# Final stage of the sixteen-head sandwich kernel: how the output generator of batch 6 is driven inside `last_part`

A Trainium2 kernel in Tile, reviewed for correctness before it was run.

## The reference

~~~python
import numpy as np
import jax
import jax.numpy as jnp
def _softmax(x, axis=-1):
    return jax.nn.softmax(x, axis=axis)
def _gelu(x):
    return jax.nn.gelu(x, approximate=True)
def _silu(x):
    return jax.nn.silu(x)
def _sigmoid(x):
    return jax.nn.sigmoid(x)
def _layernorm(x, axis=-1, eps=1e-05):
    m = jnp.mean(x, axis=axis, keepdims=True)
    v = jnp.var(x, axis=axis, keepdims=True)
    return (x - m) / jnp.sqrt(v + eps)
def _scatter_add(tgt, idx, src, axis=0):
    return tgt.at[idx].add(src)
def _segment_sum(src, seg, n):
    return jax.ops.segment_sum(src, seg, n)
kernel_name = 'mk_sandwich_d1_jaxref_r8_52352d'
def setup_inputs(seed: int=0):
    np.random.seed(seed)
    _w = jnp.asarray
    def _L0_attn_setup():
        import jax, jax.numpy as jnp
        import numpy as np
        import math
        B, T, E = (2, 256, 256)
        G, QPG, D = (4, 4, 128)
        def sinusoidal_pe(t, d, dtype):
            pos = jnp.arange(t, dtype=jnp.float32)[:, None]
            i = jnp.arange(0, d, 2, dtype=jnp.float32)
            inv_freq = jnp.exp(-(jnp.log(10000.0) * i / d))
            ang = pos * inv_freq
            pe = jnp.zeros((t, d), dtype=jnp.float32)
            pe = pe.at[:, 0::2].set(jnp.sin(ang)).at[:, 1::2].set(jnp.cos(ang))
            return pe.astype(dtype)
        key = jax.random.key(seed)
        ks = jax.random.split(key, 6)
        s = lambda fan_in: 1.0 / math.sqrt(fan_in)
        return {'x': jax.random.normal(ks[0], (B, T, E), dtype=jnp.float32), 'wq': jax.random.uniform(ks[1], (E, G * QPG * D), jnp.float32, -s(E), s(E)), 'bq': jax.random.uniform(ks[2], (G * QPG * D,), jnp.float32, -s(E), s(E)), 'wkv': jax.random.uniform(ks[3], (E, 2 * G * D), jnp.float32, -s(E), s(E)), 'bkv': jax.random.uniform(ks[4], (2 * G * D,), jnp.float32, -s(E), s(E)), 'wo': jax.random.uniform(ks[5], (G * QPG * D, E), jnp.float32, -s(G * QPG * D), s(G * QPG * D))}
    _L0_attn_in = _L0_attn_setup()
    def _L0_ffn_setup():
        import jax, jax.numpy as jnp
        import numpy as np
        H = 256
        F = 176
        E = 64
        TOP_K = 6
        CAP = 64
        SCALE = 1.0
        F_SH = 2 * F
        B, S = (1, 256)
        key = jax.random.key(seed)
        ks = jax.random.split(key, 8)
        s = 0.02
        return {'hidden_states': jax.random.normal(ks[0], (B, S, H), jnp.float32), 'gate_w': jax.random.normal(ks[1], (E, H), jnp.float32) * s, 'w_gate': jax.random.normal(ks[2], (E, H, F), jnp.float32) * s, 'w_up': jax.random.normal(ks[3], (E, H, F), jnp.float32) * s, 'w_down': jax.random.normal(ks[4], (E, F, H), jnp.float32) * s, 'sh_gate': jax.random.normal(ks[5], (F_SH, H), jnp.float32) * s, 'sh_up': jax.random.normal(ks[6], (F_SH, H), jnp.float32) * s, 'sh_down': jax.random.normal(ks[7], (H, F_SH), jnp.float32) * s}
    _L0_ffn_in = _L0_ffn_setup()
    _d = {'L0_attn_x': _L0_attn_in['x'], 'L0_attn_wq': _L0_attn_in['wq'], 'L0_attn_bq': _L0_attn_in['bq'], 'L0_attn_wkv': _L0_attn_in['wkv'], 'L0_attn_bkv': _L0_attn_in['bkv'], 'L0_attn_wo': _L0_attn_in['wo'], 'L0_ffn_gate_w': _L0_ffn_in['gate_w'], 'L0_ffn_w_gate': _L0_ffn_in['w_gate'], 'L0_ffn_w_up': _L0_ffn_in['w_up'], 'L0_ffn_w_down': _L0_ffn_in['w_down'], 'L0_ffn_sh_gate': _L0_ffn_in['sh_gate'], 'L0_ffn_sh_up': _L0_ffn_in['sh_up'], 'L0_ffn_sh_down': _L0_ffn_in['sh_down']}
    _x0 = _d['L0_attn_x']
    _d['L0_attn_x'] = jax.random.normal(jax.random.fold_in(jax.random.key(seed), 1), (8, 512, 256), dtype=_x0.dtype)
    del _x0
    return _d
def reference(L0_attn_x, L0_attn_wq, L0_attn_bq, L0_attn_wkv, L0_attn_bkv, L0_attn_wo, L0_ffn_gate_w, L0_ffn_w_gate, L0_ffn_w_up, L0_ffn_w_down, L0_ffn_sh_gate, L0_ffn_sh_up, L0_ffn_sh_down):
    def _L0_attn_ref(x, wq, bq, wkv, bkv, wo):
        import jax, jax.numpy as jnp
        import numpy as np
        import math
        B, T, E = (2, 256, 256)
        G, QPG, D = (4, 4, 128)
        def sinusoidal_pe(t, d, dtype):
            pos = jnp.arange(t, dtype=jnp.float32)[:, None]
            i = jnp.arange(0, d, 2, dtype=jnp.float32)
            inv_freq = jnp.exp(-(jnp.log(10000.0) * i / d))
            ang = pos * inv_freq
            pe = jnp.zeros((t, d), dtype=jnp.float32)
            pe = pe.at[:, 0::2].set(jnp.sin(ang)).at[:, 1::2].set(jnp.cos(ang))
            return pe.astype(dtype)
        b, t, e = x.shape
        q = (x @ wq + bq).reshape(b, t, G, QPG, D).transpose(0, 2, 3, 1, 4)
        kv = (x @ wkv + bkv).reshape(b, t, G, 1, 2 * D).transpose(0, 2, 3, 1, 4)
        k, v = (kv[..., :D], kv[..., D:])
        pe = sinusoidal_pe(t, D, x.dtype)
        q = q + pe
        k = k + pe
        scores = jnp.einsum('bgqtd,bgksd->bgqts', q, k) / math.sqrt(D)
        causal = jnp.tril(jnp.ones((t, t), dtype=bool))
        scores = jnp.where(causal, scores, -jnp.inf)
        probs = jax.nn.softmax(scores, axis=-1)
        out = jnp.einsum('bgqts,bgksd->btgqd', probs, v).reshape(b, t, G * QPG * D)
        return out @ wo
    def _L0_ffn_ref(hidden_states, gate_w, w_gate, w_up, w_down, sh_gate, sh_up, sh_down):
        import jax, jax.numpy as jnp
        import numpy as np
        H = 256
        F = 176
        E = 64
        TOP_K = 6
        CAP = 64
        SCALE = 1.0
        F_SH = 2 * F
        B, S = (1, 256)
        b, s, _ = hidden_states.shape
        x = hidden_states.reshape(-1, H)
        T = x.shape[0]
        logits = x.astype(jnp.float32) @ gate_w.astype(jnp.float32).T
        scores = jax.nn.softmax(logits, axis=-1)
        topk_w, topk_idx = jax.lax.top_k(scores, TOP_K)
        topk_w = topk_w * SCALE
        eid = topk_idx.reshape(-1)
        x_exp = jnp.repeat(x, TOP_K, axis=0)
        order = jnp.argsort(eid)
        eid_s = eid[order]
        counts = jnp.bincount(eid, length=E)
        starts = jnp.cumsum(counts) - counts
        pos = jnp.arange(T * TOP_K) - starts[eid_s]
        valid = pos < CAP
        pos_c = jnp.where(valid, pos, CAP)
        buf = jnp.zeros((E, CAP + 1, H), x.dtype).at[eid_s, pos_c].set(x_exp[order])
        g = jax.nn.silu(jnp.einsum('ech,ehf->ecf', buf, w_gate))
        u = jnp.einsum('ech,ehf->ecf', buf, w_up)
        d = jnp.einsum('ecf,efh->ech', g * u, w_down)
        out_s = jnp.where(valid[:, None], d[eid_s, pos_c], 0.0)
        out_exp = jnp.zeros_like(out_s).at[order].set(out_s)
        y = jnp.einsum('tkh,tk->th', out_exp.reshape(T, TOP_K, H), topk_w)
        y = y.astype(x.dtype).reshape(b, s, H)
        gs = jax.nn.silu(hidden_states @ sh_gate.T)
        us = hidden_states @ sh_up.T
        y = y + gs * us @ sh_down.T
        return y
    x = L0_attn_x
    x = x + _layernorm(_L0_attn_ref(_layernorm(x, axis=-1), L0_attn_wq, L0_attn_bq, L0_attn_wkv, L0_attn_bkv, L0_attn_wo), axis=-1)
    x = x + _layernorm(_L0_ffn_ref(_layernorm(x, axis=-1), L0_ffn_gate_w, L0_ffn_w_gate, L0_ffn_w_up, L0_ffn_w_down, L0_ffn_sh_gate, L0_ffn_sh_up, L0_ffn_sh_down), axis=-1)
    return x
_drawn_inputs = setup_inputs
def setup_inputs(seed=0):
    import zlib
    import numpy as np
    out = dict(_drawn_inputs(seed))
    spreads = {}
    factors = {'L0_attn_bq': 2.822,
     'L0_ffn_gate_w': 3.506,
     'L0_ffn_w_gate': 2.861,
     'L0_ffn_w_up': 2.748,
     'L0_ffn_w_down': 2.758}
    for name, (base, spread) in spreads.items():
        noise = np.random.default_rng([zlib.crc32(name.encode()), seed]).standard_normal(out[name].shape)
        drawn = base * np.exp(spread * noise) if base else spread * noise
        out[name] = jnp.asarray(drawn.astype(out[name].dtype))
    for name, factor in factors.items():
        out[name] = (out[name] * factor).astype(out[name].dtype)
    return out
~~~

## The kernel before

This version produced NaN or inf:

~~~text
output 0 (8, 512, 256): relative error nan (under 2e-2 is asked for); farthest at (6, 0, 0): nan for 0.3806452751159668; 131072 of 1048576 elements are not finite
~~~

Parts that the change does not touch are left out, as marked.

~~~python
import itertools
import math
from contextlib import ExitStack
import concourse.bass as bass
import concourse.tile as tile
from concourse import mybir
from concourse._compat import with_exitstack
from concourse.bass import ds, ts
from concourse.masks import make_identity
F32 = mybir.dt.float32
U32 = mybir.dt.uint32
I32 = mybir.dt.int32
BF16 = mybir.dt.bfloat16
AF = mybir.ActivationFunctionType
ALU = mybir.AluOpType
AX = mybir.AxisListType
P = 128
B, T, E = 8, 512, 256
NT = B * T
NI = T // P
BS = 32
AT = [0, 4, 7, 9]
NB = AT[-1] + 1
NC = E // P
G, QPG, D = 4, 4, 128
NH = G * QPG
NX, F, TOPK, CAP = 64, 176, 6, 64
FC = F // 2
NM = NX // 2
FSH = 2 * F
SH_CHUNKS = [(0, 128), (128, 128), (256, 96)]
EPS = 1e-5
NEG = -3.0e38
BIG = 3.0e38
ROW = E + NX
EARLY = 5
ET_ROWS = EARLY * T
LROW = ROW + NX
@with_exitstack
def sandwich_kernel(ctx, tc, x, wq, bq_t, wkv, bk_t, bv, wo, gate_wt, w_gate, w_up, w_down,
                    sh_gate_t, sh_up_t, sh_down_t, pe_t, out):
    nc = tc.nc
    PSUM = bass.MemoryType.PSUM
    const = ctx.enter_context(tc.tile_pool(name="const", bufs=1))
    dram = ctx.enter_context(tc.tile_pool(name="dram", bufs=1, space=bass.MemoryType.DRAM))
    small = ctx.enter_context(tc.tile_pool(name="small", bufs=4))
    ps_s = ctx.enter_context(tc.tile_pool(name="ps_s", bufs=3, space=PSUM))
    ps_m = ctx.enter_context(tc.tile_pool(name="ps_m", bufs=3, space=PSUM))
    ps_o = ctx.enter_context(tc.tile_pool(name="ps_o", bufs=1, space=PSUM))
    ex_d = [dram.tile([P, NI, NB * BS], F32, tag=f"ex{n}_d", name=f"ex{n}_d") for n in range(2)]
    x1_d = dram.tile([NT, E], F32, tag="x1_d", name="x1_d")
    xg_d = dram.tile([ET_ROWS + 1, ROW], F32, tag="xg_d", name="xg_d")
    y_d = dram.tile([2 * (ET_ROWS + CAP), E], F32, tag="y_d", name="y_d")
    lxg_d = dram.tile([NT - ET_ROWS, LROW], F32, tag="lxg_d", name="lxg_d")
    ly_d = dram.tile([NT - ET_ROWS, E], F32, tag="ly_d", name="ly_d")
    ident = const.tile([P, P], F32, tag="ident", name="ident")
    make_identity(nc, ident)
    mhalf = const.tile([P, NI], F32, tag="mhalf", name="mhalf")
    nc.gpsimd.memset(mhalf, -0.5)
    def norm_scales(tiles, name):
        n = len(tiles)
        st = small.tile([P, n, 6], F32, tag="st", name=f"st_{name}")
# ... lines 63 to 65 left out
    def scales_of(st, n, name):
        mv = small.tile([P, n, 2], F32, tag="mv", name=f"mv_{name}")
        for i in range(n):
            nc.vector.bn_aggr(mv[:, i, :], st[:, i, :])
        ve = small.tile([P, n], F32, tag="ve", name=f"ve_{name}")
        nc.vector.tensor_scalar_add(ve, mv[:, :, 1], EPS)
        rs = small.tile([P, n], F32, tag="rs", name=f"rs_{name}")
        nc.gpsimd.tensor_tensor(rs, ve, mhalf[:, :n], ALU.pow)
        return mv, rs
    def shifts(mv, rs, name):
        shift = small.tile([P, NI], F32, tag="shift", name=f"shift_{name}")
# ... lines 77 to 90 left out
    def transpose_rows(dst, rows, name):
        for c in range(NC):
            pt = ps_s.tile([P, T], F32, tag="s", name=f"pt_{name}_{c}")
# ... lines 94 to 96 left out
    with ExitStack() as part:
        def pool(name, bufs):
            return part.enter_context(tc.tile_pool(name=name, bufs=bufs))
# ... lines 100 to 103 left out
        ET = mybir.EngineType
        order = ExitStack()
        order.enter_context(tc.manual_schedule(engines={ET.PE, ET.DVE, ET.Activation, ET.Pool, ET.SP}))
        def load(ap, shape, name):
            t = wpool.tile(shape, F32, tag=name, name=name)
            nc.sync.dma_start(out=t, in_=ap)
            return t
        def load_x(b):
            t = p2.tile([P, NI, E], F32, tag="x", name=f"x_{b}")
# ... lines 113 to 125 left out
        sd_sb = wpool.tile([P, len(SH_CHUNKS), E], F32, tag="sd_sb", name="sd_sb")
        for n, (f0, fw) in enumerate(SH_CHUNKS):
            nc.sync.dma_start(out=sd_sb[:fw, n, :], in_=sh_down_t[ds(f0, fw), :])
        mask = wpool.tile([P, T], F32, tag="mask", name="mask")
# ... lines 130 to 132 left out
        identb = wpool.tile([P, P], BF16, tag="identb", name="identb")
        nc.vector.tensor_copy(identb, ident)
        keyrow = wpool.tile([P, T // 2], F32, tag="keyrow", name="keyrow")
# ... lines 136 to 138 left out
        offs = wpool.tile([P, 1], F32, tag="offs", name="offs")
        own = wpool.tile([P, 1], F32, tag="own", name="own")
# ... lines 141 to 144 left out
        ones = wpool.tile([P, P], BF16, tag="ones", name="ones")
        nc.gpsimd.memset(ones, 1.0)
        upto = wpool.tile([P, P], BF16, tag="upto", name="upto")
# ... lines 148 to 150 left out
        places = wpool.tile([P, CAP], F32, tag="places", name="places")
        nc.gpsimd.iota(places, pattern=[[1, CAP]], base=1, channel_multiplier=0,
                       allow_small_or_imprecise_dtypes=True)
        turn = wpool.tile([1, NM], F32, tag="turn", name="turn")
        nc.gpsimd.iota(turn, pattern=[[-1, NM]], base=NM, channel_multiplier=0,
                       allow_small_or_imprecise_dtypes=True)
        def zeros():
            zero = p1.tile([P, ROW], F32, tag="hid", name="zero")
# ... lines 159 to 166 left out
        NK = B * NH
# ... lines 168 to 170 left out
        def prepare(b):
            s = seqs[b] = {"kt": []}
            def rows():
                s["x"] = load_x(b) if b else x_first
            def scales():
                s["scales"] = norm_scales(tiles_of(s["x"]), f"a{b}")
            def normal():
                mv, rs = s.pop("scales")
                s["xn"] = p1.tile([P, NI, E], F32, tag="xn", name=f"xn_{b}")
                for i in range(NI):
                    normalize(s["xn"][:, i, :], s["x"][:, i, :], mv, rs, i)
            def turn():
                s["xnt"] = p2.tile([P, NC, T], F32, tag="xnt", name=f"xnt_{b}")
                transpose_rows(s["xnt"], s["xn"], f"a{b}")
            def keys(g):
                pk = ps_m.tile([P, T], F32, tag="m", name=f"pk_{b}_{g}")
# ... lines 187 to 189 left out
                kt = p2.tile([D, T], F32, tag="kt", name=f"kt_{b}_{g}", bufs=5)
                nc.vector.scalar_tensor_tensor(kt, pk, bk_sb[:, g : g + 1], pe_sb, ALU.add, ALU.add)
                s["kt"].append(kt)
            def values(i):
                if i == 0:
                    s["v"] = p2.tile([P, NI, G * D], F32, tag="v", name=f"v_{b}")
                pv = ps_m.tile([P, G * D], F32, tag="m", name=f"pv_{b}_{i}")
# ... lines 197 to 204 left out
            for g in range(G):
                yield lambda g=g: keys(g)
            for i in range(NI):
                yield lambda i=i: values(i)
        def queries(k):
            b, h = divmod(k, NH)
            pq = ps_m.tile([P, T], F32, tag="m", name=f"pq_{k}")
# ... lines 212 to 214 left out
            qt = p2.tile([D, T], F32, tag="qt", name=f"qt_{k}")
            nc.vector.scalar_tensor_tensor(qt, pq, bq_sb[:, h : h + 1], pe_sb, ALU.add, ALU.add)
            live[k] = {"qt": qt, "e": []}
        def scores(k, i):
            b, h = divmod(k, NH)
            w, l = (i + 1) * P, live[k]
            if i == 0:
                l["least"] = small.tile([P, NI], F32, tag="least", name=f"least_{k}")
                l["total"] = small.tile([P, NI], F32, tag="total", name=f"total_{k}")
            psc = ps_s.tile([P, T], F32, tag="s", name=f"psc_{k}_{i}")
            nc.tensor.matmul(psc[:, :w], lhsT=l["qt"][:, ts(i, P)], rhs=seqs[b]["kt"][h // QPG][:, :w],
                             start=True, stop=True)
            e = p2.tile([P, w], F32, tag=f"e{i}", name=f"e_{k}_{i}")
# ... lines 228 to 233 left out
        def weigh(k):
            l = live[k]
            recip = small.tile([P, NI], F32, tag="recip", name=f"recip_{k}")
            nc.vector.reciprocal(recip, l["total"])
            engine = nc.gpsimd if k < NK - 1 else nc.vector
            for n, e in enumerate(l["e"]):
                engine.tensor_scalar(e, e, recip[:, n : n + 1], 1.0, ALU.mult, ALU.mult)
        def turned(k):
            l = live[k]
            eb = p2.tile([P, NI, NB, BS], F32, tag="eb", name=f"eb_{k}", bufs=1)
# ... lines 244 to 255 left out
            l["et"] = p2.tile([P, NI, NB, BS], F32, tag="et", name=f"et_{k}")
# ... lines 257 to 259 left out
        def turned_at_once(k):
            l = live[k]
            l["et"] = p2.tile([P, NI, NB, BS], F32, tag="et", name=f"et_{k}")
            for j in range(NI):
                pt = ps_s.tile([P, NI, NI, BS], F32, tag="s", name=f"pe_{k}_{j}")
# ... lines 265 to 268 left out
        def mix(k):
            b, h = divmod(k, NH)
            l, g = live[k], h // QPG
            pav = ps_m.tile([P, NI, NI, BS], F32, tag="m", name=f"pav_{k}")
# ... lines 273 to 275 left out
            l["ao"] = p2.tile([D, T], F32, tag="ao", name=f"ao_{k}")
            on_act(l["ao"].rearrange("d (i a t) -> d i a t", i=NI, a=NI), pav.rearrange("d a i t -> d i a t"))
        def project(k):
            b, h = divmod(k, NH)
            if h == 0:
                po[b] = [ps_o.tile([P, 2, E], F32, tag=f"o{n}", name=f"po_{b}_{n}") for n in range(2)]
# ... lines 282 to 293 left out
        def route(b, xg, xt2):
            pg = ps_m.tile([P, NI, NX], F32, tag="m", name=f"pg_{b}")
# ... lines 296 to 299 left out
            most = small.tile([P, NI], F32, tag="most", name=f"most_{b}")
            nc.vector.tensor_reduce(most, pg, AX.X, ALU.max, negate=True)
            sc = p1.tile([P, NI, NX], F32, tag="sc", name=f"sc_{b}")
            total = small.tile([P, NI], F32, tag="gtotal", name=f"gtotal_{b}")
# ... lines 304 to 307 left out
            recip = small.tile([P, NI], F32, tag="grecip", name=f"grecip_{b}")
            nc.vector.reciprocal(recip, total)
            top = small.tile([P, NI, 8], F32, tag="top", name=f"top_{b}")
            left = p1.tile([P, NI, NX], F32, tag="sc", name=f"left_{b}")
# ... lines 312 to 320 left out
            chosen = p1.tile([P, NI, NX], BF16, tag="chosen", name=f"chosen_{b}")
            nc.vector.tensor_scalar(chosen, left, 0.0, None, ALU.is_lt)
            if b >= EARLY:
                yield
                pp = ps_m.tile([P, NI + 1, NX], F32, tag="m", name=f"pp_{b}")
# ... lines 326 to 331 left out
                at = table["places"] = p1.tile([P, NI, NX], F32, tag="sc", name=f"places_{b}")
                nc.vector.tensor_add(at, pp[:, :NI, :], base.unsqueeze(1).to_broadcast([P, NI, NX]))
                nc.vector.tensor_mul(at, at, chosen)
                if b + 1 < B:
                    table["base"] = p1.tile([P, NX], F32, tag="base", name=f"base_{b + 1}", bufs=2)
# ... lines 337 to 343 left out
            pc = ps_m.tile([P, 2, P], F32, tag="m", name=f"pc_{b}")
# ... lines 345 to 347 left out
            if b == 0:
                keys[0] = p2.tile([P, CAP + T // 2], F32, tag="keys", name="keys_0")
# ... lines 350 to 353 left out
            keys[0] = p2.tile([P, CAP + T // 2], F32, tag="keys", name=f"keys_{b + 1}")
            yield
            yield from best(keys[0][:, :CAP], now)
        def tables():
            pm = ps_m.tile([NX, CAP], F32, tag="m", name="pm")
            nc.tensor.matmul(pm, lhsT=ident[:, NX:], rhs=keys[0][:, :CAP], start=True, stop=True)
            both = p1.tile([NX, 2 * CAP], F32, tag="both", name="both")
            nc.vector.tensor_copy(both[:, :CAP], keys[0][:NX, :CAP])
            nc.vector.tensor_copy(both[:, CAP:], pm)
            first = p1.tile([NX, CAP], F32, tag="first", name="first")
# ... lines 364 to 367 left out
            pk = ps_m.tile([P, NM], F32, tag="m", name="pslot")
# ... lines 369 to 371 left out
            none = p1.tile([P, NM], F32, tag="none", name="none")
            nc.vector.tensor_scalar(none, pk, 0.0, own, ALU.is_equal, ALU.mult)
            row = p1.tile([P, NM], F32, tag="row", name="row")
            nc.vector.tensor_scalar(row, pk, 0.0, float(ET_ROWS - NT), ALU.is_equal, ALU.mult)
            nc.vector.tensor_sub(row, row, pk)
            idx = p1.tile([P, NM, 2], U32, tag="idx", name="idx")
# ... lines 378 to 380 left out
        def free_slots():
            first, both = table["first"], p1.tile([NX, 2 * CAP], F32, tag="both", name="taken")
            nc.vector.tensor_scalar(both[:, :CAP], first, 0.0, None, ALU.is_gt)
            taken = p1.tile([NX, 1], F32, tag="taken", name="taken_sum")
            nc.vector.tensor_reduce(taken, both[:, :CAP], AX.X, ALU.add)
            nc.vector.tensor_scalar(both[:, CAP:], ident[:NX, :NX], taken, None, ALU.mult)
            onesf = p1.tile([NX, P], F32, tag="onesf", name="onesf")
            nc.vector.memset(onesf, 1.0)
            room = p1.tile([NX, 1], F32, tag="room", name="room")
            nc.vector.tensor_scalar(room, first[:, CAP - 1 :], 0.0, None, ALU.is_equal)
            yield
            pf = ps_m.tile([P, 2, NX], F32, tag="m", name="pfree")
            nc.tensor.matmul(pf[:, 0, :], lhsT=onesf, rhs=both[:, CAP:], start=True, stop=True)
            nc.tensor.matmul(pf[0:1, 1, :], lhsT=room, rhs=ident[:NX, :NX], start=True, stop=True)
            table["base"] = p1.tile([P, NX], F32, tag="base", name=f"base_{EARLY}", bufs=2)
            nc.vector.tensor_copy(table["base"], pf[:, 0, :])
            any_ = p1.tile([1, NM], F32, tag="any", name="any")
            nc.vector.tensor_reduce(any_, pf[0:1, 1, :].rearrange("o (m k) -> o m k", k=2), AX.X, ALU.max)
            yield
            lst = p1.tile([1, 1 + NM], F32, tag="lst", name="lst")
# ... lines 401 to 409 left out
            work = table["work"] = p1.tile([1, 1 + NM], I32, tag="work", name="work")
# ... lines 411 to 414 left out
        def start_pair(m):
            l = pairs[m] = {"m": m}
            l["gx"] = p3.tile([P, ROW], F32, tag="gx", name=f"gx_{m}", bufs=3)
# ... lines 418 to 420 left out
        def load_gate_up(key):
            l = pairs[key]
            m = l["m"]
            l["wgu"] = p3.tile([P, 2, 2, 2, F], F32, name=f"wgu_{key}", **l.get("wgu_at", {"tag": "wgu"}))
# ... lines 425 to 427 left out
        def load_down(key):
            l = pairs[key]
            m = l["m"]
            l["wd"] = p3.tile([FC, 2, 2, E], F32, name=f"wd_{key}", **l.get("wd_at", {"tag": "wd"}))
            nc.sync.dma_start(out=l["wd"].rearrange("p e c h -> p e (c h)"),
                              in_=w_down[ds(m * 2, 2)].rearrange("e (p c) h -> p e (c h)", p=FC))
        def turn_rows(key):
            l = pairs[key]
            pt = ps_s.tile([P, 2, P], F32, tag="s", name=f"ptx_{key}")
# ... lines 437 to 439 left out
            l["gxt"] = p3.tile([P, 2, P], F32, tag="gxt", name=f"gxt_{key}")
            on_dve(l["gxt"], pt)
            l["gw"] = p3.tile([P, 2], F32, tag="gw", name=f"gw_{key}", bufs=4)
            nc.vector.tensor_copy(l["gw"], l["gx"][:, E + 2 * key : E + 2 * key + 2])
        def gate_up(key):
            l = pairs[key]
            pgu = ps_m.tile([P, 2, F], F32, tag="m", name=f"pgu_{key}")
# ... lines 447 to 450 left out
            l["hid"] = p3.tile([P, F], F32, tag="xhid", name=f"hid_{key}")
# ... lines 452 to 458 left out
        def turn_hidden(key):
            l = pairs[key]
            pt = ps_s.tile([P, 2, P], F32, tag="s", name=f"pth_{key}")
# ... lines 462 to 464 left out
            l["ht"] = p3.tile([FC, 2, P], F32, tag="ht", name=f"ht_{key}")
            on_dve(l["ht"], pt[:FC])
        def down(key):
            l = pairs[key] if key == "late" else pairs.pop(key)
            pd = ps_m.tile([P, E], F32, tag="m", name=f"pd_{key}")
            for c in range(2):
                for e in range(2):
                    nc.tensor.matmul(pd[ts(e, CAP), :], lhsT=l["ht"][:, c, ts(e, CAP)],
                                     rhs=l["wd"][:, e, c, :], start=c == 0, stop=c == 1)
            dd = p3.tile([P, E], F32, tag="dd", name=f"dd_{key}")
            if key == "late":
                l["dd"] = dd
                on_act(dd, pd)
                return
            for e in range(2):
                rows = slice(e * CAP, (e + 1) * CAP)
                nc.scalar.mul(dd[rows, :], pd[rows, :], l["gw"][rows, e : e + 1])
            nc.gpsimd.indirect_dma_start(
                out=y_d[:, :], out_offset=bass.IndirectOffsetOnAxis(ap=table["idx"][:, key, 1:2], axis=0),
                in_=dd, in_offset=None, compute_op=ALU.add)
        def marks(m, scores, places_, name, pool, tag):
            at = small.tile([P, 2, NI, 2], F32, tag="at", name=f"at_{name}")
            for n, t in enumerate((places_, scores)):
                nc.vector.tensor_copy(at[:, n, :, :], t[:, :, ds(m * 2, 2)])
            t = pool.tile([P, 2, NI, 2, CAP], F32, tag=tag, name=f"marks_{name}")
            shape = [P, NI, 2, CAP]
            nc.vector.tensor_tensor(t[:, 0], at[:, 0].unsqueeze(3).to_broadcast(shape),
                                    places.unsqueeze(1).unsqueeze(1).to_broadcast(shape), ALU.is_equal)
            nc.vector.tensor_tensor(t[:, 1], t[:, 0], at[:, 1].unsqueeze(3).to_broadcast(shape), ALU.mult)
            return t[:, 0].rearrange("p i e c -> p i (e c)"), t[:, 1].rearrange("p i e c -> p i (e c)")
        def gather(key, parts):
            pt = ps_s.tile([P, 2, P], F32, tag="s", name=f"ptx_{key}")
            terms = [(xg[:, i, :E].rearrange("s (p c) -> s c p", c=2), mark[:, i, :])
                     for xg, mark in parts for i in range(NI)]
            for c in range(2):
                for n, (rows, mark) in enumerate(terms):
                    nc.tensor.matmul(pt[:, c, :], lhsT=rows[:, c, :], rhs=mark, start=n == 0, stop=n == len(terms) - 1)
            gxt = pairs[key]["gxt"] = p3.tile([P, 2, P], F32, tag="gxt", name=f"gxt_{key}")
            on_dve(gxt, pt)
        def turn_scores(marked, name, pool, tag, bufs=None):
            pt = ps_s.tile([P, T], F32, tag="s", name=f"pgt_{name}")
            for i in range(NI):
                nc.tensor.transpose(pt[:, ts(i, P)], marked[:, i, :], ident)
            gt = pool.tile([P, T], F32, tag=tag, name=f"gt_{name}", bufs=bufs)
            on_act(gt, pt)
            return gt
        def experts():
            yield from tables()
            yield
            yield from free_slots()
            yield
            for m in range(NM + 5):
                if m < NM:
                    start_pair(m)
                for behind_, step in ((5, down), (4, turn_hidden), (3, gate_up), (2, turn_rows),
                                      (1, load_gate_up), (2, load_down)):
                    if 0 <= m - behind_ < NM:
                        step(m - behind_)
                yield
                if 0 <= m - 3 < NM:
                    gate_up_hidden(m - 3)
                if m == NM + 4:
                    pairs["all"] = True
                yield
        def output(b, y, x1):
            mv, rs = norm_scales(tiles_of(y), f"y{b}")
            yield
            shift = shifts(mv, rs, f"y{b}")
            for i in range(NI):
                scale_on_act(y[:, i, :], y[:, i, :], rs, shift, i)
            for i in range(NI):
                nc.gpsimd.tensor_add(x1[:, i, :], x1[:, i, :], y[:, i, :])
            yield
            nc.sync.dma_start(out=rows_of(out, b * T), in_=x1)
            yield
        def finish(b, tags):
            ys = [q.tile([P, NI, E], F32, tag=tag, name=f"y{n}_{b}") for n, (q, tag) in enumerate(tags[:2])]
            for k in range(2):
                nc.sync.dma_start(out=ys[k], in_=rows_of(y_d, k * (ET_ROWS + CAP) + b * T))
            x1 = residual(b, *tags[2])
            yield
            nc.vector.tensor_add(ys[0], ys[0], ys[1])
            yield
            yield from output(b, ys[0], x1)
        def residual(b, q, tag):
            x1 = q.tile([P, NI, E], F32, tag=tag, name=f"x1_{b}")
            nc.sync.dma_start(out=x1, in_=rows_of(x1_d, b * T))
            return x1
        def shared(b, xt2, l, banks="mmmmmm"):
            hid = p1.tile([P, len(SH_CHUNKS), T], F32, tag="hid", name=f"hid_{b}")
            banks = iter(banks)
            for n, (f0, fw) in enumerate(SH_CHUNKS):
                pgu = []
                for w_sb, name in ((sg_sb, "psg"), (su_sb, "psu")):
                    tag = next(banks)
                    pp = {"m": ps_m, "s": ps_s}[tag].tile([P, T], F32, tag=tag, name=f"{name}_{b}_{n}")
                    for c in range(NC):
                        nc.tensor.matmul(pp[:fw, :], lhsT=w_sb[:, c, ds(f0, fw)], rhs=xt2[:, c, :],
                                         start=c == 0, stop=c == NC - 1)
                    pgu.append(pp)
                gs = p2.tile([P, T], F32, tag="gs", name=f"gs_{b}_{n}", bufs=1)
                nc.scalar.activation(gs[:fw, :], pgu[0][:fw, :], AF.Tanh, scale=0.5)
                yield
                nc.vector.scalar_tensor_tensor(gs[:fw, :], gs[:fw, :], 1.0, pgu[0][:fw, :], ALU.add, ALU.mult)
                nc.vector.scalar_tensor_tensor(hid[:fw, n, :], gs[:fw, :], 0.5, pgu[1][:fw, :], ALU.mult, ALU.mult)
                yield
            def products(i, py, first, last):
                for n, (f0, fw) in enumerate(SH_CHUNKS):
                    nc.tensor.matmul(py, lhsT=hid[:fw, n, ts(i, P)], rhs=sd_sb[:fw, n, :], start=first and n == 0,
                                     stop=last and n == len(SH_CHUNKS) - 1, skip_group_check=True)
            if b == B - 1:
                l["py"] = [ps_o.tile([P, 2, E], F32, tag=f"o{n}", name=f"py_{b}_{n}") for n in range(2)]
                for i in range(NI):
                    products(i, l["py"][i // 2][:, i % 2, :], i % 2 == 0, False)
                yield
                return
            y = l["y"] = p1.tile([P, NI, E], F32, tag="y", name=f"y_{b}")
            for n in range(2):
                py = ps_m.tile([P, 2, E], F32, tag="m", name=f"py_{b}_{n}")
                for k in range(2):
                    i = 2 * n + k
                    products(i, py[:, k, :], k == 0, b < EARLY)
                    if b >= EARLY:
                        nc.tensor.matmul(py[:, k, :], lhsT=l["gt"][:, ts(i, P)], rhs=l["dd"], start=False, stop=True,
                                         skip_group_check=True)
                on_act(y[:, ts(n, 2), :], py)
            yield
            nc.sync.dma_start(out=rows_of(y_d, b * T) if b < EARLY else rows_of(ly_d, b * T - ET_ROWS), in_=y)
            yield
        def feed_forward(b):
            xt, sums = seqs[b]["x"], po.pop(b)
            l = {}
            def copies():
                l["o"] = p1.tile([P, NI, E], F32, tag="xn", name=f"o_{b}")
                for n in range(2):
                    nc.scalar.copy(l["o"][:, ts(n, 2), :], sums[n])
            def scales(src, name):
                l["scales"] = norm_scales(tiles_of(src), f"{name}{b}")
            def residual_sums():
                mv, rs = l.pop("scales")
                for i in range(NI):
                    normalize(l["o"][:, i, :], l["o"][:, i, :], mv, rs, i)
                for i in range(NI):
                    nc.gpsimd.tensor_add(xt[:, i, :], xt[:, i, :], l["o"][:, i, :])
            def store():
                nc.sync.dma_start(out=rows_of(x1_d, b * T), in_=xt)
            def rows():
                mv, rs = l.pop("scales")
                l["xg"] = p1.tile([P, NI, ROW], F32, tag="xg", name=f"xg_{b}")
                for i in range(NI):
                    normalize(l["xg"][:, i, :E], xt[:, i, :], mv, rs, i)
            def turn():
                l["xt2"] = p1.tile([P, NC, T], F32, tag="xt2", name=f"xt2_{b}")
                transpose_rows(l["xt2"], l["xg"], f"f{b}")
            def gate():
                l["r"] = route(b, l["xg"], l["xt2"])
                l["f"] = shared(b, l["xt2"], l, "mmssms" if b == B - 2 else "mmmmmm")
                next(l["r"])
            def go(which, n=1):
                return lambda: [next(l[which]) for _ in range(n)]
            steps = {
                "2D": copies, "3B": lambda: scales(l["o"], "o"), "3D": residual_sums,
                "4D": lambda: scales(xt, "f"), "5A": store, "5B": rows,
                "6A": turn, "7A": gate,
                "8D": go("r"), "9D": go("r"),
            }
            if b < B - 2:
                steps |= {"8A": go("f"), "8B": go("f"), "9A": go("f"), "9B": go("f"), "11A": go("f"), "11B": go("f")}
            if b < EARLY:
                return steps | {"10A": go("r"), "10D": go("r", 2),
                                "11D": go("r", 2), "12A": go("f"), "12D": go("r", 2), "13A": go("f"), "13D": go("r", 2)}
            def mark():
                l["marks"] = marks(table["m"], l["xg"][:, :, E:ROW], table["places"], b, p1, "y")
            def gather_rows():
                gather("late", [(l["xg"], l["marks"][0])])
                l["gt"] = turn_scores(l.pop("marks")[1], b, *((p1, "xn") if b == EARLY else (p2, "kt", 5)))
            def begin_output():
                x1 = residual(b, p1, "xn") if b == EARLY else xt
                l["out"] = output(b, l["y"], x1)
                next(l["out"])
            def down_late():
                down("late")
                l["dd"] = pairs["late"]["dd"]
            steps |= {
                "10A": go("r"), "10B": mark, "10D": gather_rows, "11D": lambda: gate_up("late"),
                "12A": lambda: gate_up_hidden("late"), "12B": lambda: turn_hidden("late"), "12D": down_late,
            }
            if b < B - 2:
                return steps | {"13A": go("f"), "13D": lambda: [next(l["f"]), begin_output()],
                                "14B": go("out"), "15A": go("out")}
            steps["shared"], steps["output"] = go("f"), begin_output
            return steps
        def last_part(before, spare):
            b, xt, sums = B - 1, seqs[B - 1]["x"], po.pop(B - 1)
            l = {}
            shared6, output6 = before["shared"], before["output"]
            shared6()
            mv, rs = norm_scales([sums[i // 2][:, i % 2, :] for i in range(NI)], f"o{b}")
            shared6()
            shared6()
            shift = shifts(mv, rs, f"o{b}")
            two = p2.tile([P, 2, NI * E], F32, tag="v", name="o_xt2")
            o, xt2 = two[:, 0].rearrange("p (i e) -> p i e", i=NI), two[:, 1].rearrange("p (c t) -> p c t", c=NC)
            st = small.tile([P, NI, 6], F32, tag="st", name=f"st_f{b}")
            for i in range(NI):
                scale_on_act(o[:, i, :], sums[i // 2][:, i % 2, :], rs, shift, i)
                nc.vector.tensor_add(xt[:, i, :], xt[:, i, :], o[:, i, :])
                nc.vector.bn_stats(st[:, i, :], xt[:, i, :])
            mv, rs = scales_of(st, NI, f"f{b}")
            shared6()
            shared6()
            shift = shifts(mv, rs, f"f{b}")
            nc.sync.dma_start(out=rows_of(x1_d, b * T), in_=xt)
            xg = p1.tile([P, NI, ROW], F32, tag="xg", name=f"xg_{b}")
            for i in range(NI):
                if i % 2:
                    scale_on_act(xg[:, i, :E], xt[:, i, :], rs, shift, i)
                else:
                    normalize(xg[:, i, :E], xt[:, i, :], mv, rs, i)
            transpose_rows(xt2, xg, f"f{b}")
            shared6()
            r, f = route(b, xg, xt2), shared(b, xt2, l, "msmsms")
            next(r)
            shared6()
            next(r)
            next(f)
            next(r)
            next(r)
            marked = marks(table["m"], xg[:, :, E:ROW], table["places"], b, p2, "x")
            next(f)
            next(f)
            gather("late", [(xg, marked[0])])
            gt = turn_scores(marked[1], b, p2, "kt", 5)
            next(f)
            gate_up("late")
            next(f)
            gate_up_hidden("late")
            next(f)
            turn_hidden("late")
            next(f)
            down("late")
            py = l["py"]
            for i in range(NI):
                nc.tensor.matmul(py[i // 2][:, i % 2, :], lhsT=gt[:, ts(i, P)], rhs=pairs["late"]["dd"],
                                 start=False, stop=True, skip_group_check=True)
            shared6()
            output6()
            mv, rs = norm_scales([py[i // 2][:, i % 2, :] for i in range(NI)], f"y{b}")
            shift = shifts(mv, rs, f"y{b}")
            y = p2.tile([P, NI, E], F32, tag="xnt", name=f"y_{b}")
            for i in range(NI):
                scale_on_act(o[:, i, :], py[i // 2][:, i % 2, :], rs, shift, i)
                nc.vector.tensor_add(xt[:, i, :], xt[:, i, :], o[:, i, :])
                if i % 2:
                    nc.sync.dma_start(out=rows_of(out, b * T)[:, i - 1 : i + 1, :], in_=xt[:, i - 1 : i + 1, :])
            for n in range(2):
                nc.scalar.copy(y[:, ts(n, 2), :], py[n])
            nc.sync.dma_start(out=rows_of(ly_d, b * T - ET_ROWS), in_=y)
            for _ in spare:
                pass
        EARLY_TAGS = [(p3, "wgu"), (p3, "wd")]
        def finish_early():
            rows = [finish(b, EARLY_TAGS + [[(p1, "xn"), (p2, "xnt")][b % 2]]) for b in range(EARLY)]
            yield
            for t in range(2 * EARLY + 3):
                for b in range(EARLY):
                    if 0 <= t - 2 * b < 5:
                        next(rows[b])
                yield
        for u in prepare(0):
            u()
        queries(0)
        behind, ahead = {}, iter(())
        routed, zeroing = experts(), zeros()
        twice, finishing = False, False
        FIRST_FREE = (EARLY + 1) * NH + 6
        def side(s, place):
            behind.pop(f"{s}{place}", lambda: None)()
        for k in range(NK):
            b, s = divmod(k, NH)
            active = k >= EARLY * NH + 14
            scores(k, 0)
            scores(k, 1)
            if 0 <= k - 1 < NK - 2:
                turned(k - 1)
            scores(k, 2)
            scores(k, 3)
            if k == NK - 1:
                turned_at_once(k - 1)
            weigh(k)
            if twice and not finishing:
                next(routed, None)
            side(s, "A")
            if k >= 3:
                project(k - 3)
            side(s, "B")
            if active:
                next(routed, None)
            if s == 7:
                next(ahead, lambda: None)()
            if k + 1 < NK:
                queries(k + 1)
            if k >= 2:
                mix(k - 2)
            if active and not finishing:
                next(routed, None)
            if not b:
                next(zeroing, None)
                next(zeroing, None)
            if k == FIRST_FREE:
                work = table["work"]
                table["rest"] = nc.values_load(work[0:1, 0:1], min_val=0, max_val=NM - 1)
                table["m"] = nc.values_load(work[0:1, 1:2], (ET.DVE, ET.SP), min_val=0, max_val=NM - 1)
                pairs["late"] = {"m": table["m"], "wgu_at": {"tag": "wgu_late", "bufs": 1},
                                 "wd_at": {"tag": "wd_late", "bufs": 1}}
                load_gate_up("late")
                load_down("late")
            if s == 2 and b:
                behind = feed_forward(b - 1)
            side(s, "D")
            if s == 5 and b + 1 < B:
                ahead = prepare(b + 1)
            u = next(ahead, None) if 5 <= s else None
            if u:
                u()
            twice = active and k > EARLY * NH + NH
            if twice:
                next(routed, None)
            if active and not finishing and "all" in pairs:
                routed, finishing = finish_early(), True
        mix(NK - 2)
        project(NK - 3)
        project(NK - 2)
        turned_at_once(NK - 1)
        mix(NK - 1)
        project(NK - 1)
        last_part(behind, routed)
        order.close()
        with tc.For_i(0, table["rest"], 1) as n:
            m = nc.values_load(table["work"][0:1, ds(n + 2, 1)], (ET.DVE, ET.SP), min_val=0, max_val=NM - 1)
            pairs["late"] = {"m": m}
            load_gate_up("late")
            load_down("late")
            parts, gts = [], []
            for b in range(EARLY, B):
                q, tag = [(p1, "hid"), (p2, "v"), (p2, "v")][b - EARLY]
                xg = q.tile([P, NI, LROW], F32, tag=tag, name=f"rest_xg_{b}")
                nc.sync.dma_start(out=xg, in_=rows_of(lxg_d, b * T - ET_ROWS))
                q, tag = [(p1, "y"), (p2, "x"), (p2, "x")][b - EARLY]
                mark, marked = marks(m, xg[:, :, E:ROW], xg[:, :, ROW:], f"rest_{b}", q, tag)
                parts.append((xg, mark))
                gts.append(turn_scores(marked, f"rest_{b}", p2, "kt", 5))
            gather("late", parts)
            gate_up("late")
            gate_up_hidden("late")
            turn_hidden("late")
            down("late")
            for b in range(EARLY, B):
                y = p2.tile([P, NI, E], F32, tag="xnt", name=f"rest_y_{b}")
                nc.sync.dma_start(out=y, in_=rows_of(ly_d, b * T - ET_ROWS))
                for i in range(NI):
                    py = ps_m.tile([P, E], F32, tag="m", name=f"rest_py_{b}_{i}")
                    nc.tensor.matmul(py, lhsT=gts[b - EARLY][:, ts(i, P)], rhs=pairs["late"]["dd"], start=True, stop=True)
                    nc.vector.tensor_add(y[:, i, :], y[:, i, :], py)
                nc.sync.dma_start(out=rows_of(ly_d, b * T - ET_ROWS), in_=y)
                for _ in output(b, y, residual(b, p1, "xn")):
                    pass
def _positions():
    import numpy as np
    f = np.float32
    inv = np.exp(-(np.log(f(10000.0)) * np.arange(0, D, 2, dtype=f) / f(D))).astype(f)
    ang = np.arange(T, dtype=f)[:, None] * inv
    pe = np.zeros((T, D), f)
    pe[:, 0::2], pe[:, 1::2] = np.sin(ang), np.cos(ang)
    return pe.T
def kernel(**inputs):
    import numpy as np
    import concourse.bacc as bacc
    from concourse.bass_utils import run_bass_kernel_spmd
    a = {k: np.asarray(v) for k, v in inputs.items()}
    bkv = a["L0_attn_bkv"].reshape(G, 2, D)
    ins = {
        "x": a["L0_attn_x"].reshape(NT, E),
        "wq": a["L0_attn_wq"],
        "bq_t": a["L0_attn_bq"].reshape(NH, D).T,
        "wkv": a["L0_attn_wkv"],
        "bk_t": bkv[:, 0].T,
        "bv": bkv[:, 1].reshape(G * D),
        "wo": a["L0_attn_wo"],
        "gate_wt": a["L0_ffn_gate_w"].T,
        "w_gate": a["L0_ffn_w_gate"],
        "w_up": a["L0_ffn_w_up"],
        "w_down": a["L0_ffn_w_down"],
        "sh_gate_t": a["L0_ffn_sh_gate"].T,
        "sh_up_t": a["L0_ffn_sh_up"].T,
        "sh_down_t": a["L0_ffn_sh_down"].T,
        "pe_t": _positions(),
    }
    nc = bacc.Bacc("TRN2", target_bir_lowering=False, num_devices=1)
    arrays, args = {}, []
    for name, v in ins.items():
        v = np.ascontiguousarray(v)
        arrays[f"in_{name}"] = v
        args.append(nc.dram_tensor(f"in_{name}", v.shape, mybir.dt.from_np(v.dtype), kind="ExternalInput").ap())
    args.append(nc.dram_tensor("out_dram", (NT, E), F32, kind="ExternalOutput").ap())
    with tile.TileContext(nc) as tc:
        sandwich_kernel(tc, *args)
    r = run_bass_kernel_spmd(nc, [arrays], core_ids=[0])
    return r.results[0]["out_dram"].reshape(B, T, E)
~~~

## The change

The previous version left one whole batch of the output unwritten, because the output generator of batch 6 was started and never carried to its store. The change makes `steps["output"]` resumable: the first call creates the generator and runs its statistics, and each later call advances it one stage. `last_part` now calls it twice more after the spare early-batch work, so that scaling, the residual sum and the store to `out` are issued for batch 6. The residual is taken straight from the resident tile `xt`, which avoids another load.

~~~diff
--- before.py
+++ after.py
@@ -651,9 +651,9 @@
             }
             if b < B - 2:
                 return steps | {"13A": go("f"), "13D": lambda: [next(l["f"]), begin_output()],
                                 "14B": go("out"), "15A": go("out")}
-            steps["shared"], steps["output"] = go("f"), begin_output
+            steps["shared"], steps["output"] = go("f"), lambda: next(l["out"]) if "out" in l else begin_output()
             return steps
         def last_part(before, spare):
             b, xt, sums = B - 1, seqs[B - 1]["x"], po.pop(B - 1)
             l = {}
@@ -721,8 +721,10 @@
                 nc.scalar.copy(y[:, ts(n, 2), :], py[n])
             nc.sync.dma_start(out=rows_of(ly_d, b * T - ET_ROWS), in_=y)
             for _ in spare:
                 pass
+            output6()
+            output6()
         EARLY_TAGS = [(p3, "wgu"), (p3, "wd")]
         def finish_early():
             rows = [finish(b, EARLY_TAGS + [[(p1, "xn"), (p2, "xnt")][b % 2]]) for b in range(EARLY)]
             yield
~~~

## The check

The check is the build for the chip, then a run in the instruction-level simulator with its race detector on. The run must end, and the outputs must be finite and agree with the reference within bounds. The ways it can end:

A. it passes
B. a data race: two accesses to the same memory (SBUF, PSUM or DRAM) that nothing orders, a PSUM bank conflict among them
C. a semaphore race: a wait that different increments can meet, or an increment or clear that is not ordered with a wait and can change what the wait sees
D. deadlock or hang: instructions wait on each other for ever, whether the build finds the cycle, the simulator stops, or the run times out
E. NaN or inf turns up in an output or on the way
F. wrong values: finite, but they differ from the reference by more than the check allows
G. a read of memory that was never written or still holds another tile's data, or an access out of bounds
H. the build refuses the kernel: no space, an operand or instruction that the hardware rules do not allow, or a check of the builder such as low-precision accumulation
I. the chip stops the program with an error

## The review, before the run

**Counts of generator steps.** `output` has three yields: statistics, then scale and residual add, then the store. For batch 6, `output6()` inside `last_part` reaches the first. The two new calls reach the second and third, so `nc.sync.dma_start(out=rows_of(out, b * T), in_=x1)` is issued. `"out" in l` is false on the first call and true afterwards. That closes the old NaN, whose 131072 bad elements are exactly 512 x 256, one batch.

**`y` of batch 6.** `shared(6)` has eight yields, and `last_part` calls `shared6()` eight times. The seventh call fills `y` (p1, tag "y") and the eighth stores it to `ly_d`. The last batch puts its `y` in p2 "xnt" and its marks in p2 "x", so nothing else in `last_part` takes p1 "y". Safe.

**Small tiles.** `mv_y6` and `rs_y6` now stay live across the statistics of batch 7 and whatever `spare` still holds. The pool has 4 buffers per tag, so one held slot leaves three. A lesser worry.

**The residual tile of batch 6.** This place deserves the least trust. `begin_output` uses `x1 = residual(b, p1, "xn") if b == EARLY else xt`. For b = 6 that is `x_6`, in p2 with tag "x". The old version passed `xt` to the generator but never reached an instruction that touched it. The last accesses to `x_6` were then steps "5A" and "5B" during batch 7. Now the Pool adds and the output DMA use `x_6` at the very end of `last_part`.

Between those points `last_part` runs `marked = marks(table["m"], ..., b, p2, "x")`. That is a third tile on the same tag. The pool line is left out, but the rest of the code points to two buffers:
- The final loop places its three live mark tiles as p1 "y", p2 "x", p2 "x".
- Batch 5 reloads its residual because `x_7` takes the slot of `x_5`.

Live "x" tiles when `marks_7` is first written:
- `x_7`, needed by `nc.vector.tensor_add(xt[:, i, :], xt[:, i, :], o[:, i, :])` in the last output loop.
- `x_6`, now needed by `nc.gpsimd.tensor_add(x1[:, i, :], ...)` and the store.
- `marks_7`, which needs a third slot.

A slot is released only after all accessors of its tile. Could the `x_6` adds run ahead of the marks? They need `shift` and `rs`, which come from `norm_scales(tiles_of(y), "y6")`. That is DVE work issued in `output6()`, after `marks_7` in the code. `manual_schedule` covers PE, DVE, Activation, Pool and SP, so DVE should keep program order.

The cycle closes as follows. The `marks_7` write on DVE waits for the release of `x_6`. That release waits for the Pool add. The add waits for ACT scaling, which waits for DVE statistics queued behind `marks_7`. The slot of `x_7` offers no escape, because its last uses are behind `marks_7` too. The scheduler should find no progress at build time.

A residual reloaded from `x1_d` into a free tag, as batch 5 does, would avoid it. `x_6` is already stored there by "5A".

**Data hazards.** Tile orders the DRAM store and the load of `ly_d` and `x1_d`. The new store writes rows of `out` that only the final loop may rewrite. No new PSUM bank is used, and the matmul flags are untouched.

**Shapes and numerics.** The stages are the same as those run for batch 5, with the same shapes and scaling. Nothing new in precision.

The remaining doubt is whether "x" has a third buffer in the hidden lines, in which case the change looks complete.

Chances: A 11%, B 2%, C 1%, D 76%, E 1%, F 2%, G 4%, H 3%, I 0%.
Forecast: D.

## The result

The version deadlocked.

~~~text
DeadlockException: Deadlock detected!
Tile marks_7_11044 (needed by I-11045, InstTensorTensor from kernel.py::491) is waiting for a slot of tag 'x' of pool 'p2' (bufs=2); all of that tag's slots are held by x_6_6191, x_7_7569.
Tile gs_7_1_11055 (needed by I-11056, InstActivation from kernel.py::566) is waiting for a slot of tag 'gs' of pool 'p2' (bufs=1); all of that tag's slots are held by gs_7_0_11012.
If the tiles on a line above must be live at the same time, raise bufs= for their tag or give some of them another tag.
  line 872, in kernel: with tile.TileContext(nc) as tc:
~~~

## The repair

A later version passed the same check. Against the failing version:

~~~diff
--- before.py
+++ after.py
@@ -684,19 +684,19 @@
             transpose_rows(xt2, xg, f"f{b}")
             shared6()
             r, f = route(b, xg, xt2), shared(b, xt2, l, "msmsms")
             next(r)
             shared6()
             next(r)
             next(f)
             next(r)
             next(r)
-            marked = marks(table["m"], xg[:, :, E:ROW], table["places"], b, p2, "x")
+            marked = marks(table["m"], xg[:, :, E:ROW], table["places"], b, p2, "xnt")
             next(f)
             next(f)
             gather("late", [(xg, marked[0])])
             gt = turn_scores(marked[1], b, p2, "kt", 5)
             next(f)
             gate_up("late")
             next(f)
             gate_up_hidden("late")
             next(f)
~~~

## Why

**The fault.** The two calls `output6()` added after `for _ in spare:` give `x_6` new accesses at the very end of `last_part`. Before the change its last accesses were the steps "5A" and "5B" of batch 6, which ran among the heads of batch 7. `begin_output` picks `x1 = residual(b, p1, "xn") if b == EARLY else xt`, so for batch 6 the residual is the resident tile `x_6`. In the earlier version the generator stopped after `norm_scales` and never touched `xt`. The slot of `x_6` was therefore free in time, and that version ran to the end with one batch unwritten.

**Slots.** The tool gives tag `x` of `p2` as `bufs=2`. Three tiles of that tag are now wanted at once:
- `x_6`, until the Pool adds and the store of the two new calls;
- `x_7`, until the last output loop of `last_part`;
- `marks_7`, from `marked = marks(table["m"], ..., b, p2, "x")`.

**Code order.**
1. `x_6` and `x_7` are loaded by `prepare`.
2. `last_part` writes `gs_7_0` in the first `next(f)`.
3. It writes `marks_7`.
4. It reads `gs_7_0` on DVE in the second `next(f)`, and writes `gs_7_1` on ACT in the third.
5. Much later comes the first `output6()`, whose statistics of `y_6` run on DVE (`nc.vector.bn_aggr`).
6. After `spare` come the scaling on ACT with the Pool adds on `x_6`, then the store.

**The cycle.** The first write of `marks_7` on DVE waits for a slot. `x_6`, an earlier tile, frees its slot only after its add and store. The add needs the scaled `y`, which needs the DVE statistics, and those stand behind `marks_7` on DVE. `x_7` is also used behind `marks_7`, by the DVE adds of the last output loop, so its slot is no way out.

**The second line of the message** follows from the first. `gs` has one buffer, and the DVE reads of `gs_7_0` are queued behind `marks_7`, so `gs_7_1` cannot start. Those reads take only `gs_7_0` and the PSUM products of the shared part, none of which depends on `marks_7`. That they had not run supports DVE keeping code order under `manual_schedule`. If ACT keeps code order too, it stands at `gs_7_1`, ahead of the scaling of batch 6.

**The repair** is one line: `marks_7` takes tag `"xnt"`. Inside `last_part`, tag `x` then holds only `x_6` and `x_7`, two tiles for two buffers. No space is added, because marks are 2 x 4 x 2 x 64 = 1024 fp32 elements per partition and `xnt` is 2 x 512 = 1024.

A slot is free there. `xnt` is declared without its own `bufs`, like `x`, so it has two as well. Among its other late users are `x1_1` and `x1_3` of `finish_early`. `x1_1` spans `t` = 2 to 6; `x1_3` starts at 6, after the last step of batch 1, so at most one is live. `y_7` comes after the PE reads of `marks_7`. This removes the cycle, not only the report, and the later version passed. The calls `output6()` stay as they are.

Reloading batch 6's residual from `x1_d` into another tag might also cure it (not run).

**Not settled.** The text of `manual_schedule` and the pool lines of `p2` are not printed. Whether the deadlock would remain with DVE free to reorder was not run.

## On a chip

No program came out of the build, so nothing reached a chip. If these slots and this order were emitted with waits all the same, DVE would wait for a release that depends on work behind it. The Trainium skill's page "Debugging Trainium Hangs" names unsatisfiable dependencies as a usual cause of hangs; no run shows it here.

## The review in hindsight

The review was right in letter and cause. The deciding step was to ask what else the two new calls keep alive: it found that `xt` is passed as the residual for batch 6, that its last accesses had been "5A" and "5B", and that `marks(..., b, p2, "x")` is a third tile on that tag.

It inferred two buffers from the final loop, which puts its three mark tiles in p1 "y", p2 "x" and p2 "x". The tool confirmed `bufs=2`. It then closed the cycle through the DVE statistics behind `marks_7` instead of stopping at "three tiles, two slots".

It did not carry the stall on to ACT, where `gs_7_1` waits for `gs_7_0`. That line is a consequence and changes nothing in the forecast. Its doubt about the `small` slots is not borne out: the message names no tag of that pool, and the passing version keeps both calls.

## What to carry to other kernels

When a change resumes a generator or adds a late step, list each tile the new step touches and find where its last access used to be. Every later tile of the same tag may have been relying on the slot that this access released. Count the live tiles of the tag at the first write of the newest one, then check whether the releasing work, or anything it depends on, stands behind that write on its engine or needs the new tile. When the message lists several waiting tiles, look for the one whose wait explains the others.
